# A change to a kernel

A Trainium2 kernel in raw Bass. Each change is traced through the code before it is run; then its result is given, and at the end why.

## The inputs

The reference program's inputs, by name, type and shape:

~~~text
x: float32 [6250, 256]
src: int32 [200000]
dst: int32 [200000]
edge_weight: float32 [200000]
L0_gnn_weight: float32 [256, 256]
L0_gnn_bias: float32 [256]
L0_mix_Wq: float32 [256, 256]
L0_mix_bq: float32 [256]
L0_mix_Wk: float32 [256, 256]
L0_mix_bk: float32 [256]
L0_mix_Wv: float32 [256, 256]
L0_mix_bv: float32 [256]
L0_mix_Wo: float32 [256, 256]
L0_mix_bo: float32 [256]
L0_mix_W1: float32 [256, 1024]
L0_mix_b1: float32 [1024]
L0_mix_W2: float32 [1024, 256]
L0_mix_b2: float32 [256]
L0_mix_ln1_g: float32 [256]
L0_mix_ln1_b: float32 [256]
L0_mix_ln2_g: float32 [256]
L0_mix_ln2_b: float32 [256]
L0_ffn_gamma: float32 [256]
L0_ffn_beta: float32 [256]
L0_ffn_Wr: float32 [256, 8]
L0_ffn_br: float32 [8]
L0_ffn_W1: float32 [8, 256, 512]
L0_ffn_b1: float32 [8, 512]
L0_ffn_W2: float32 [8, 512, 256]
L0_ffn_b2: float32 [8, 256]
~~~

## The kernel

This version passes the check below. Parts that the changes do not touch are left out, as marked.

~~~python
import concourse.bass as bass
from concourse import mybir
from contextlib import ExitStack
F32 = mybir.dt.float32
BF16 = mybir.dt.bfloat16
F16 = mybir.dt.float16
F32R = mybir.dt.float32r
I32 = mybir.dt.int32
I16 = mybir.dt.int16
U32 = mybir.dt.uint32
ALU = mybir.AluOpType
ACT = mybir.ActivationFunctionType
AX = mybir.AxisListType.X
ds = bass.ds
P = 128
N = 6250
NE = 200000
D = 256
KC = D // P
NH = 8
DH = D // NH
FF = 1024
FC = FF // P
E = 8
H = 512
HC = H // P
EPS = 1e-5
NB = -(-N // P)
LASTN = N - (NB - 1) * P
GB = 4
FULL = NB // GB
# ... lines 32 to 77 left out
ZEROS = 400
assert KP * RUN <= DUMP
# ... lines 80 to 85 stand in the diff
    return b * 5 // 6
def kv_at(s):
    return [b for b in range(NB) if kv_step(b) == s]
def local(g, s):
    return s - (BEGIN + g * EVERY)
TOPK = 2
PT = 2 * P
CAP = NB * P + PT
# ... lines 94 to 114 left out
def wait(eng, sem, value, passed=None):
# ... lines 116 to 119 left out
class Chain:
    def __init__(self, eng, sem, passed=None):
        self.eng, self.sem, self.base, self.off, self.k, self.passed = eng, sem, 0, 0, 0, passed
    def __call__(self, ins, apart=False):
        self.k += 1
        ins.then_inc(self.sem, 1)
        (wait_apart if apart else wait)(self.eng, self.sem, self.off + (self.base + self.k), self.passed)
# ... lines 127 to 157 left out
WHOLE = float(1 << 23)
def program(nc, x, src, dst, edge_weight, gnn_w, gnn_b, Wq, bq, Wk, bk, Wv, bv, Wo, bo,
# ... lines 160 to 166 stand in the diff
    with ctx:
        def sem(name):
            return ctx.enter_context(nc.semaphore(name))
        def alloc(stack, name, shape, dt=F32):
            return stack.enter_context(nc.sbuf_tensor(name, shape, dt))
# ... lines 172 to 175 left out
        b1_cols = alloc(ctx, "b1_cols", [P, E, HC])
        ps = [ctx.enter_context(nc.psum_tensor(f"ps{i}", [P, 512], F32)) for i in range(8)]
        early = ExitStack()
        wg_sb = alloc(early, "wg_sb", [P, KC, D])
        wkv_sb = alloc(early, "wkv_sb", [P, KC, 2 * D])
        wq_sb = alloc(early, "wq_sb", [P, KC, D])
        wo_sb = alloc(early, "wo_sb", [P, KC, D])
        w1_sb = alloc(early, "w1_sb", [P, KC, FF])
        w2_sb = alloc(early, "w2_sb", [P, FC, D])
        bkv_b = alloc(early, "bkv_b", [P, 2 * D])
        row_b = alloc(early, "row_b", [P, 7, D])
# ... lines 187 to 194 stand in the diff
        stats = alloc(early, "stats", [P, GB, 6])
        gmv = alloc(early, "gmv", [P, GB, 2])
        grs = alloc(early, "grs", [P, GB])
        fmv = alloc(early, "fmv", [P, GB, 2])
        frs = alloc(early, "frs", [P, GB])
# ... lines 200 to 209 left out
        before = alloc(sorting, "before", [P, DUP, DUP, CH], BF16)
        fresh = alloc(sorting, "fresh", [P, CH, NB + 1])
        k16 = alloc(sorting, "k16", [P, 2])
        zeros = alloc(sorting, "zeros", [P, ZEROS], BF16)
# ... lines 214 to 245 left out
        xn1 = alloc(sorting, "xn1", [P, GB, D])
        xnT1 = alloc(sorting, "xnT1", [P, KC, GB * P])
# ... lines 248 to 261 left out
        rows = [alloc(early, f"rows{h}", [P, HALF, D]) for h in range(ROWS)]
        hot = [alloc(early, f"hot{h}", [P, HALF, P]) for h in range(HOTS)]
# ... lines 264 to 275 stand in the diff
        tmp = qneg[:, :, :].rearrange("p c n -> p (c n)").rearrange("p (t d) -> p t d", d=D)
        fin = alloc(early, "fin", [P, GB, D])
        h1 = alloc(early, "h1", [P, GB, D])
        hT = xnT
        uT = alloc(early, "uT", [P, FC, GB * P])
# ... lines 281 to 283 left out
        vaug = h1[:, :, :].rearrange("p t d -> p (t d)")[:, 0:2 * KC * (P + 4)].rearrange("p (a c e) -> p a c e", a=2, c=KC)
        R = alloc(early, "R", [P, NB + 1, D])
# ... lines 286 to 338 left out
        xb = [work[:, 3 + k, :].rearrange("p (t d) -> p t d", d=D) for k in range(2)]
# ... lines 340 to 342 left out
        mixw_in = sem("mixw_in")
# ... lines 344 to 354 left out
        z_ready = sem("z_ready")
# ... lines 356 to 367 left out
        xn_done = sem("xn_done")
        tr_done = sem("tr_done")
        trc_done = sem("trc_done")
        kv_done = sem("kv_done")
# ... lines 372 to 385 left out
        kvbd_done = sem("kvbd_done")
        iota_done = sem("iota_done")
# ... lines 388 to 410 stand in the diff
        qphi_done = sem("qphi_done")
        att_done = sem("att_done")
        attn_done = sem("attn_done")
        wo_done = sem("wo_done")
        var1_done = sem("var1_done")
        std1_done = sem("std1_done")
        h1_done = sem("h1_done")
        trh_done = sem("trh_done")
        trhc_done = sem("trhc_done")
        ff1_done = sem("ff1_done")
        relu_done = sem("relu_done")
# ... lines 422 to 461 left out
        xb_in = [sem(f"xb_in{k}") for k in range(2)]
# ... lines 463 to 466 left out
        MIXW_DMAS = 18
        LATE_DMAS = 4
        SCAT_ALL = NQ * CH // STREAMS * 16
        STORES = 16 * (FULL + 1)
# ... lines 471 to 478 left out
        def blocks(g):
            return GB if g < FULL else 1
        def stores_before(g, k):
            return 16 * len(range(k, g + 1, 3))
        def sends_before(g, k):
            return sum(16 * TOPK * blocks(n) for n in range(k, g + 1, ZB))
# ... lines 485 to 488 left out
        def _(sp):
# ... lines 490 to 495 left out
            def load_x(to, g, nb, done):
                if nb == GB:
                    sp.dma_start(to[:, :, :], x[ds(g * (GB * P), GB * P), :].rearrange("(t p) d -> p t d", p=P)).then_inc(done, 16)
                else:
                    sp.dma_start(to[0:LASTN, 0, :], x[FULL * GB * P:N, :]).then_inc(done, 16)
            load_x(xin, 0, GB, x_in)
            for w, a in ((wg_sb[:, :, :], gnn_w), (wkv_sb[:, :, 0:D], Wk), (wkv_sb[:, :, D:2 * D], Wv),
                         (wq_sb[:, :, :], Wq), (wo_sb[:, :, :], Wo), (w1_sb[:, :, :], W1), (w2_sb[:, :, :], W2)):
                sp.dma_start(w, a.rearrange("(c p) n -> p c n", p=P)).then_inc(mixw_in, 16)
            for n, a in enumerate((bo, b2, ln1_g, ln1_b, ln2_g, ln2_b, gnn_b)):
                sp.dma_start(row_b[:, n, :], a.partition_broadcast(P)).then_inc(mixw_in, 16)
            sp.dma_start(bkv_b[:, 0:D], bk.partition_broadcast(P)).then_inc(mixw_in, 16)
            sp.dma_start(bkv_b[:, D:2 * D], bv.partition_broadcast(P)).then_inc(mixw_in, 16)
# ... lines 509 to 524 stand in the diff
            table = slots[0:NSLOT, :].rearrange("(g p) c -> p g c", p=P)
            def load_slots(w):
# ... lines 527 to 529 left out
                lo = FIRST if w == 0 else 0
# ... lines 531 to 556 stand in the diff
                sp.dma_start(br_b[:, :], br.partition_broadcast(P)).then_inc(late_in, 16)
# ... lines 558 to 560 left out
            def store_resid(g):
                row = g * (GB * P)
                sp.wait_ge(mix_done, g + 1)
                sp.dma_start(resid[row:row + blocks(g) * P, :].rearrange("(t p) d -> p t d", p=P),
                             fin[:, 0:blocks(g), :]).then_inc(resid_stored, 16)
# ... lines 566 to 588 stand in the diff
                    first_tail_loads()
            store_resid(FULL)
            def store_v(g):
                row = g * (GB * P)
                sp.wait_ge(v_done, g + 1)
                if g < FULL:
                    sp.dma_start(out[row:row + GB * P, :].rearrange("(t p) d -> p t d", p=P),
                                 y[g % 3][:, :, :]).then_inc(v_stored[g % 3], 16)
                else:
# ... lines 598 to 604 stand in the diff
                    sp.wait_ge(v_stored[g % 3], stores_before(g - 3, g % 3))
                    load_rows(y[g % 3], resid, g, y_in[g % 3])
            store_v(0)
            load_xb(2)
            sp.wait_ge(resid_stored, STORES)
# ... lines 610 to 617 left out
            def load_pair(i):
# ... lines 619 to 627 left out
                row = sp.value_load(row_i[0:1, i:i + 1], min_val=0, max_val=E * CAP)
                sp.dma_start(zt[i % RING][:, 0:width(i), :],
                             routed[ds(row, width(i) * P), :].rearrange("(t p) c -> p t c", p=P)).then_inc(zt_in[i % RING], 16)
# ... lines 631 to 646 left out
        def _(pool):
            seq = Chain(pool, pool_seq)
            pool.memset(zeros[:, :], 0.0).then_inc(z_ready, 1)
# ... lines 650 to 654 left out
            pool.iota(blank[:, :, :].rearrange("p t c -> p (t c)").bitcast(I16).rearrange("p (t c) -> p t c", c=RECW)[:, :, RECW - 1],
                      [[1, ZW0 // RECW]], base=0, channel_multiplier=0).then_inc(z_ready, 1)
# ... lines 657 to 702 left out
            pool.wait_ge(sup_stored, STORES)
# ... lines 704 to 773 left out
        def _(pe):
            pe.wait_ge(consts, 1)
            pe.wait_ge(z_ready, 1)
# ... lines 777 to 797 left out
            pe.matmul(counts, lhsT=zeros[:, 0:P], rhs=zeros[:, 0:NB * CH], start=False, stop=True).then_inc(tot_done, 1)
# ... lines 799 to 801 left out
            def transposes(nb, source, banks, done):
                for c in range(KC):
                    for j in range(nb):
                        last = pe.transpose(ps[banks[c]][:, j * P:(j + 1) * P], source[:, j, c * P:(c + 1) * P], ident[:, :])
                last.then_inc(done, 1)
# ... lines 807 to 847 left out
            def products(i, j):
                if j == 0:
                    pe.wait_ge(trc_done, i + 1)
# ... lines 851 to 856 left out
            def turn(i, nb):
                pe.wait_ge(xn_done, i + 1)
                if not (isinstance(i, int) and i == 0):
                    pe.wait_ge(trc_done, i)
# ... lines 861 to 876 left out
            pe.wait_ge(mixw_in, 16 * MIXW_DMAS)
# ... lines 878 to 887 left out
            def sum_half(s):
                h, o = s % ROWS, s % HOTS
                pe.wait_ge(hot_done, s + 1)
                for q in range(UNITS):
# ... lines 892 to 894 left out
                    for t in range(2):
# ... lines 896 to 914 stand in the diff
                n = P if b < NB - 1 else LASTN
# ... lines 916 to 918 left out
                                     rhs=vaug[0:n, b % 2, c, 0:P + 1], start=False, stop=False, skip_group_check=True)
# ... lines 920 to 929 stand in the diff
                T = nb * P
# ... lines 931 to 935 left out
                for hh in range(KC):
                    pe.matmul(ps[6 + hh][:, 0:T], lhsT=kvbd[:, hh, :], rhs=qphi[:, hh, 0:T], start=True, stop=True)
                    last = pe.matmul(ps[4 + hh][:, 0:T], lhsT=ksel[:, hh, :], rhs=qphi[:, hh, 0:T], start=True, stop=True)
# ... lines 939 to 946 left out
            def hidden(n, nb, chunks):
                T = nb * P
                if 0 in chunks:
                    pe.wait_ge(trhc_done, n + 1)
                for f in chunks:
                    if f >= 2:
                        pe.wait_ge(relu_done, n * FC + (f - 1))
                    for c in range(KC):
                        last = pe.matmul(ps[4 + f % 2][:, 0:T], lhsT=w1_sb[:, c, f * P:(f + 1) * P], rhs=hT[:, c, 0:T],
                                         start=(c == 0), stop=(c == KC - 1))
                    last.then_inc(ff1_done, 1)
            def contracted(n, j, nb):
                if j == 0:
                    pe.wait_ge(relu_done, n * FC + FC)
                for f in range(FC):
                    last = pe.matmul(ps[6 + j // 2][:, (j % 2) * D:(j % 2 + 1) * D], lhsT=uT[:, f, j * P:(j + 1) * P],
                                     rhs=w2_sb[:, f, :], start=(f == 0), stop=(f == FC - 1))
# ... lines 964 to 976 stand in the diff
                    accumulate(NB - 1)
                    pe.matmul(ps[7][:, 0:2 * (P + 4)], lhsT=ones[:, :], rhs=nought[:, 0:2 * (P + 4)],
# ... lines 979 to 1008 stand in the diff
                    for j in range(nb):
# ... lines 1010 to 1018 left out
            def ranked(g, nb):
                pe.wait_ge(mask_done, g + 1)
                row = either[:, 0:nb, :].rearrange("p t e -> p (t e)")
                pe.matmul(ps[7][:, 0:nb * E], lhsT=tri_l[:, :], rhs=row, start=True, stop=True)
                pe.matmul(ps[7][:, GB * E:(GB + nb) * E], lhsT=ones[:, :], rhs=row, start=True, stop=True).then_inc(rank_done, 1)
# ... lines 1024 to 1089 left out
        def _(act):
            act.wait_ge(z_ready, 2)
# ... lines 1092 to 1105 left out
            def copy_transposed(n, nb, banks, wait, to, done):
                T = nb * P
                act.wait_ge(wait, n + 1)
                for c in range(KC):
                    last = act.activation(to[:, c, 0:T], ps[banks[c]][:, 0:T], ACT.Copy)
                last.then_inc(done, 1)
# ... lines 1112 to 1128 left out
            def count(q):
                if not (isinstance(q, int) and q == 0):
                    act.wait_ge(t1v_done, q)
                act.activation(nrun[:, :, 1:NB + 1], tally[:, ds(q * CH, CH), :], ACT.Copy,
# ... lines 1133 to 1135 left out
            def take(i, j, nb):
# ... lines 1137 to 1140 left out
                if j == nb - 1:
                    act.wait_ge(sup_read, i * GB + nb)
                    act.dma_start(support[ds(i * (GB * P), nb * P), :].rearrange("(t p) d -> p t d", p=P),
                                  sup_sb[:, 0:nb, :]).then_inc(sup_stored, 16)
            def deviate(i, nb):
# ... lines 1146 to 1151 stand in the diff
                act.wait_ge(moments_done, i * 3 + 1)
                act.activation(fmv[:, 0:nb, 0], total[:, 0, 0:nb], ACT.Copy, scale=1.0 / D)
                act.activation(less_mean[:, 0:nb], total[:, 0, 0:nb], ACT.Copy, scale=-1.0 / D).then_inc(moments_done, 1)
                act.wait_ge(moments_done, i * 3 + 2)
                for j in range(nb):
                    last = act.activation(xn1[:, j, :], xin[:, j, :], ACT.Square, bias=less_mean[:, j:j + 1],
# ... lines 1158 to 1160 left out
                act.activation(frs[:, 0:nb], total[:, 1, 0:nb], ACT.Sqrt, bias=eps_col[:, 0:1], scale=1.0 / D).then_inc(std_done, 1)
            def normalise(i, nb):
                act.wait_ge(scale_done, i + 1)
                if not (isinstance(i, int) and i == 0):
                    act.wait_ge(tr_done, i)
                for j in range(nb):
                    last = act.activation(xn1[:, j, :], xin[:, j, :], ACT.Identity, bias=shift1[:, j:j + 1], scale=frs[:, j:j + 1])
                last.then_inc(xn_done, 1)
            def pair(i, nb, nxt, kept):
                if not (isinstance(i, int) and i == 0):
# ... lines 1171 to 1179 left out
                if nxt:
                    normalise(i + 1, nxt)
# ... lines 1182 to 1187 stand in the diff
            deviate(0, GB)
            normalise(0, GB)
            copy_transposed(0, GB, (4, 7), tr_done, xnT1, trc_done)
# ... lines 1191 to 1204 left out
            def keys(b):
                if b >= 2:
                    act.wait_ge(acc_done, b - 1)
                act.wait_ge(kraw_done, b + 1)
# ... lines 1209 to 1215 stand in the diff
                if s + AHEAD_HOT < STEPS_G:
# ... lines 1217 to 1233 stand in the diff
                            act.activation(qneg[:, hh, 0:nb * P], qneg[:, hh, 0:nb * P], ACT.Exp).then_inc(qexp_done, 1)
# ... lines 1235 to 1242 stand in the diff
            def turned(g):
                T = blocks(g) * P
                act.wait_ge(zt_done, g + 1)
                for c in range(KC):
                    last = act.activation(zT[:, c, 0:T], ps[4 + c][:, 0:T], ACT.Copy)
                last.then_inc(ztc_done, 1)
            def deviation(g):
                nb = blocks(g)
                act.wait_ge(var_t, g + 1)
                act.activation(lrs[:, g % 2, 0:nb], lrs[:, g % 2, 0:nb], ACT.Sqrt).then_inc(std_t, 1)
            def odds(g):
                nb = blocks(g)
# ... lines 1255 to 1285 left out
            def take_up(i):
# ... lines 1287 to 1292 left out
                act.activation(w1_sel[q][:, :], w_all[:, ds(e, 1), 0, :].rearrange("p e n -> p (e n)"), ACT.Copy).then_inc(w1_done, 1)
# ... lines 1294 to 1313 left out
        def _(dve):
# ... lines 1315 to 1337 left out
            def flag(q, k, n, kept=False):
                if not kept:
                    dve.wait_ge(oh_read, n - 1)
                dve.tensor_tensor(out=flagged(q, k, kept),
                                  in0=bkt[:, ds(q * BATCH, BATCH)].rearrange("p (j c) -> p j c", c=CH)[:, :, None, :].to_broadcast([P, JT, NB, CH]),
                                  in1=iota_b[:, None, :, :].to_broadcast([P, JT, NB, CH]), op=ALU.is_equal).then_inc(oh_done, 1)
# ... lines 1344 to 1354 left out
            dve.tensor_tensor(out=gspan[:, 1, :], in0=gspan[:, 0, :], in1=gcount[:, :], op=ALU.subtract).then_inc(gspan_done, 1)
# ... lines 1356 to 1384 left out
            def position(q, k, kept):
# ... lines 1386 to 1389 left out
                dve.scalar_tensor_tensor(out=rank[:, :, :], in0=first[:, :, 0:NB].rearrange("p c b -> p b c"), scalar=float(RUN),
                                         in1=ps[1][:, 0:NB * CH].rearrange("p (b c) -> p b c", c=CH),
                                         op0=ALU.mult, op1=ALU.add).then_inc(t1v_done, 1)
# ... lines 1393 to 1403 left out
                seq(dve.scalar_tensor_tensor(out=low_b[:, :], in0=pos[:, :], scalar=float(HIGHS), in1=high_b[:, :],
                                             op0=ALU.add, op1=ALU.subtract))
            def spread_out(q, k):
# ... lines 1407 to 1409 left out
                seq(dve.tensor_tensor(out=place[:, :, :, :], in0=low3.to_broadcast([P, JT, RUN, CH]),
                                      in1=iota_r[:, None, :, :].to_broadcast([P, JT, RUN, CH]), op=ALU.is_equal))
                dve.tensor_tensor(out=piece[:, :, 0:KP, :], in0=high3.to_broadcast([P, JT, KP, CH]),
                                  in1=iota_k[:, None, :, :].to_broadcast([P, JT, KP, CH]), op=ALU.is_equal)
                dve.tensor_tensor(out=spread[:, :, :, :, :].rearrange("p j r f c -> p (j r) f c"),
                                  in0=place[:, :, :, :].rearrange("p j r c -> p (j r) c")[:, :, None, :].to_broadcast([P, JT * RUN, NF, CH]),
                                  in1=fields[:, ds(q * JT, JT), :, :].rearrange("p j f c -> p j (f c)")[:, :, None, :].to_broadcast([P, JT, RUN, NF * CH]),
                                  op=ALU.mult).then_inc(op_done, 1)
            def moments(source, nb, m, done):
                for j in range(nb):
                    last = dve.bn_stats(out=stats[:, j, :], in_=source[:, j, :])
                seq(last, apart=True)
                for j in range(nb):
                    last = dve.bn_aggr(out=m[:, j, :], in_=stats[:, j, :])
                last.then_inc(done, 1)
# ... lines 1425 to 1432 stand in the diff
                if not kept:
                    flag(i * 2 + 1, 1, i * 2 + (NQ + 1))
# ... lines 1435 to 1444 left out
            dve.wait_ge(mixw_in, 16 * MIXW_DMAS)
# ... lines 1446 to 1452 left out
            def close_keys():
                dve.wait_ge(kvacc_done, 1)
                for c in range(KC):
                    o = c * (P + 4)
                    seq(dve.tensor_copy(out=ksum[:, c:c + 1], in_=ps[7][:, o + P:o + P + 1]))
                    seq(dve.scalar_tensor_tensor(out=kvbd[:, c, :], in0=bkv_b[:, D + c * P:D + (c + 1) * P], scalar=ksum[:, c:c + 1],
                                                 in1=ps[7][:, o:o + P], op0=ALU.mult, op1=ALU.add))
# ... lines 1460 to 1463 left out
            def wide(row, nb):
                return row_b[:, row:row + 1, :].to_broadcast([P, nb, D])
# ... lines 1466 to 1487 left out
            def select(s):
# ... lines 1489 to 1492 left out
                dve.tensor_tensor(out=is_low[h][:, :, :], in0=iota_x[:, :, :],
                                  in1=t_low[a][:, None, col:col + HALF].to_broadcast([P, P, HALF]), op=ALU.is_equal).then_inc(is_low_done, 1)
            def carry_on(s):
# ... lines 1496 to 1498 left out
                for q in range(UNITS):
                    for t in range(2):
                        g = s * HALF + q * 2 + t
                        there = R[:, ds(where[q * 2 + t], 1), :].rearrange("p a d -> p (a d)")
                        if g:
                            dve.wait_ge(carried, g)
# ... lines 1505 to 1519 stand in the diff
            def phi(b):
                dve.wait_ge(kexp_done, b + 1)
                if b >= 2:
# ... lines 1523 to 1541 stand in the diff
                for hh in range(KC):
                    dve.tensor_scalar(out=qneg[:, hh, 0:T], in0=ps[4 + hh][:, 0:T], scalar1=bq_col[:, hh:hh + 1], scalar2=0.0,
                                      op0=ALU.add, op1=ALU.min).then_inc(qneg_done, 1)
                    last = dve.tensor_scalar(out=qphi[:, hh, 0:T], in0=ps[4 + hh][:, 0:T], scalar1=bq_col[:, hh:hh + 1], scalar2=0.0,
                                             op0=ALU.add, op1=ALU.max)
                seq(last)
                for hh in range(KC):
                    dve.wait_ge(qexp_done, n * KC + (hh + 1))
                    last = dve.tensor_tensor(out=qphi[:, hh, 0:T], in0=qphi[:, hh, 0:T], in1=qneg[:, hh, 0:T], op=ALU.add)
                last.then_inc(qphi_done, 1)
            def weigh_heads(n, nb, step):
                T = nb * P
                if step == 0:
                    dve.wait_ge(att_done, n + 1)
                    for hh in range(KC):
                        last = dve.tensor_scalar(out=attnT[:, hh, 0:T], in0=ps[4 + hh][:, 0:T], scalar1=1e-6, scalar2=None, op0=ALU.add)
                    seq(last)
                    dve.reciprocal(out=attnT[:, 0, 0:T], in_=attnT[:, 0, 0:T])
                else:
                    seq(dve.reciprocal(out=attnT[:, 1, 0:T], in_=attnT[:, 1, 0:T]))
                    for hh in range(KC):
                        last = dve.tensor_tensor(out=attnT[:, hh, 0:T], in0=ps[6 + hh][:, 0:T], in1=attnT[:, hh, 0:T], op=ALU.mult)
                    last.then_inc(attn_done, 1)
            def add_halves(nb, to, base, banks):
                for q in range(-(-nb // 2)):
                    w = min(2, nb - 2 * q)
                    last = dve.tensor_tensor(out=to[:, 2 * q:2 * q + w, :], in0=base[:, 2 * q:2 * q + w, :],
                                             in1=ps[banks + q][:, 0:w * D].rearrange("p (t d) -> p t d", d=D), op=ALU.add)
                return last
            def layer_norm(n, nb, t, m, r, std_ready, rows_gb, to):
                dve.wait_ge(std_ready, n + 1)
                seq(dve.reciprocal(out=r[:, 0:nb], in_=r[:, 0:nb]))
                for j in range(nb):
                    last = dve.scalar_tensor_tensor(out=t[:, j, :], in0=t[:, j, :], scalar=m[:, j, 0:1], in1=row_b[:, rows_gb[0], :],
                                                    op0=ALU.subtract, op1=ALU.mult)
                seq(last)
                for j in range(nb):
                    last = dve.scalar_tensor_tensor(out=to[:, j, :], in0=t[:, j, :], scalar=r[:, j:j + 1], in1=row_b[:, rows_gb[1], :],
                                                    op0=ALU.mult, op1=ALU.add)
                return last
            def finish(g, nb):
                seq(layer_norm(g, nb, fin, fmv, frs, std2_done, (4, 5), fin))
                dve.wait_ge(xf_in, g * 16 + 16)
                dve.tensor_tensor(out=fin[:, 0:nb, :], in0=fin[:, 0:nb, :], in1=xf[:, 0:nb, :], op=ALU.add).then_inc(mix_done, 1)
            for s in range(STREAMS):
                dve.wait_ge(scattered[s], SCAT_ALL)
            dve.wait_ge(sup_stored, STORES)
# ... lines 1589 to 1592 left out
            convert(0, FIRST)
# ... lines 1594 to 1600 stand in the diff
                last = dve.tensor_copy(out=dest_i[:, k * w:(k + 1) * w], in_=ps[k][:, 0:w])
            last.then_inc(dest_done, 1)
            dve.wait_ge(dest_done, 1)
            dve.wait_ge(r_zero, 16)
            select(2)
            for s in range(STEPS_G):
# ... lines 1607 to 1609 left out
                if s % WIN == 1 and s // WIN + 1 < NWIN:
# ... lines 1611 to 1618 stand in the diff
                for g in range(FULL + 1):
                    l, nb = local(g, s), blocks(g)
                    if l == 13:
# ... lines 1622 to 1624 left out
                        add_halves(nb, fin, h1, 6).then_inc(fin_read, 1)
# ... lines 1626 to 1640 stand in the diff
                        seq(add_halves(nb, tmp, xn, 4))
                        moments(tmp, nb, gmv, var1_done)
                    if l == 7:
                        layer_norm(g, nb, tmp, gmv, grs, std1_done, (2, 3), h1).then_inc(h1_done, 1)
                    if l == 9:
                        dve.wait_ge(trh_done, g + 1)
                        dve.tensor_tensor(out=h1[:, 0:nb, :], in0=h1[:, 0:nb, :], in1=wide(1, nb), op=ALU.add)
            def read(g):
                k, nb = g % 3, blocks(g)
                dve.wait_ge(xb_in[g % 2], 16 * (g // 2 + 1))
                dve.wait_ge(y_in[k], 16 * (g // 3 + 1))
                base = xb[g % 2]
                seq(dve.tensor_tensor(out=base[:, 0:nb, :], in0=R[:, g * GB:g * GB + nb, :], in1=base[:, 0:nb, :], op=ALU.add))
                dve.scalar_tensor_tensor(out=y[k][:, 0:nb, :], in0=base[:, 0:nb, :], scalar=0.0, in1=y[k][:, 0:nb, :],
                                         op0=ALU.max, op1=ALU.add).then_inc(v_done, 1)
            def spread_of(g):
                k, nb = g % 3, blocks(g)
# ... lines 1658 to 1660 left out
                seq(last, apart=True)
# ... lines 1662 to 1664 left out
                dve.tensor_scalar(out=lrs[:, g % 2, 0:nb], in0=lmv[:, g % 2, 0:nb, 1], scalar1=1.0 + EPS, scalar2=EPS * EPS,
                                  op0=ALU.mult, op1=ALU.add).then_inc(var_t, 1)
# ... lines 1667 to 1681 left out
            def prefer(n):
# ... lines 1683 to 1692 left out
                dve.tensor_tensor(out=gw[:, 0:nb, 0], in0=top[:, 0:nb, 1], in1=top[:, 0:nb, 0], op=ALU.subtract).then_inc(gap_done, 1)
# ... lines 1694 to 1804 left out
            def choose(i):
# ... lines 1806 to 1811 left out
                dve.tensor_copy(out=b1_sel[q][:, :], in_=b1_cols[:, ds(e, 1), :].rearrange("p e f -> p (e f)")).then_inc(picked, 1)
# ... lines 1813 to 1872 left out
~~~

## The check

Each version is built for the chip and then run in the instruction-level simulator with its race detector on. The run must end, and the outputs must be finite and agree with the reference within bounds. A version can fail by a data race, a semaphore race, a deadlock, NaN or inf, wrong values, a read of memory that it has not written, or a refusal by the build. The simulator fills memory that was never written with NaN and refuses most reads of bytes that still belong to an earlier tile. The race detector takes semaphore waits and drains, with what follows from them, as order. Queue order serves between TensorE's matmuls and transposes, except in the row-tile case below; on another engine it does not order a compute instruction's write after an earlier compute instruction's read, whatever the distance. It also counts as data races, when nothing orders them, two engines on one PSUM bank and 32-partition quadrant, reads included; two matmuls from different row tiles of one tiling mode into one bank and quadrant; and two Pool instructions in which different Q7 cores both read or both write the same 16 partitions, the cores being counted from each operand's start partition. A wait on an engine's compute instruction covers its earlier compute instructions. Most reads of SBUF or PSUM bytes last written under another tensor's name are refused, padding included.

## Change 1, to the kernel above

~~~diff
--- before.py
+++ after.py
@@ -80,6 +80,7 @@
 KV_LAST = (NB - 1) * 5 // 6
 BEGIN = KV_LAST + 2
 EVERY = 12
+CHUNKS = {8: range(0, 2), 9: range(2, 5), 10: range(5, FC)}
 LOADED = BEGIN + FULL * EVERY + 12
 assert BEGIN + FULL * EVERY + 16 < STEPS_G
 def kv_step(b):
@@ -160,7 +161,8 @@
             W1, b1, W2, b2, ln1_g, ln1_b, ln2_g, ln2_b, gamma, beta, Wr, br, eW1, eb1, eW2, eb2, out):
     support = nc.dram_tensor("support", (NB * P, D), F32).ap()
     slots = nc.dram_tensor("slots", (NSLOT + STREAMS * DUMP, RECW), BF16).ap()
-    xnb = nc.dram_tensor("xnb", (NB * P, D), F32).ap()
+    xnr = nc.dram_tensor("xnr", (NB * P, D), F32).ap()
+    xnt = nc.dram_tensor("xnt", ((FULL + 1) * P, KC * GB * P), F32).ap()
     resid = nc.dram_tensor("resid", (NB * P, D), F32).ap()
     routed = nc.dram_tensor("routed", (E * CAP + PT, ZW), F32).ap()
     ctx = ExitStack()
@@ -187,8 +189,6 @@
         bq_col = alloc(early, "bq_col", [P, KC])
         b1_col = alloc(early, "b1_col", [P, FC])
         blockones = alloc(early, "blockones", [P, P])
-        mv = alloc(early, "mv", [P, NB, 2])
-        rstd = alloc(early, "rstd", [P, NB])
         kvbd = alloc(early, "kvbd", [P, KC, P])
         ksum = alloc(early, "ksum", [P, KC])
         ksel = alloc(early, "ksel", [P, KC, P])
@@ -264,12 +264,13 @@
         is_low = [alloc(early, f"is_low{h}", [P, P, HALF], BF16) for h in range(2)]
         iota_x = alloc(early, "iota_x", [P, P, HALF], BF16)
         nought = alloc(early, "nought", [P, 2 * (P + 4)])
-        apart = alloc(early, "apart", [P, 432 - E * HC])
-        xa = alloc(early, "xa", [P, GB, D])
+        apart = alloc(early, "apart", [P, 432 - E * HC + 160])
+        qT = alloc(early, "qT", [P, KC, GB * P])
         xf = alloc(early, "xf", [P, GB, D])
         xn = alloc(early, "xn", [P, GB, D])
-        xb2 = alloc(early, "xb2", [P, GB, D])
+        kT1 = alloc(early, "kT1", [P, KC, GB * P])
         xnT = alloc(early, "xnT", [P, KC, GB * P])
+        kT = (xnT, kT1)
         qneg = alloc(early, "qneg", [P, KC, GB * P])
         qphi = alloc(early, "qphi", [P, KC, GB * P])
         attnT = xnT
@@ -388,23 +389,19 @@
         flags_done = sem("flags_done")
         flags_summed = sem("flags_summed")
         dest_done = sem("dest_done")
-        xa_in = sem("xa_in")
+        kt_in = [sem(f"kt_in{k}") for k in range(2)]
+        qt_in = sem("qt_in")
+        xn_in = sem("xn_in")
+        xnr_stored = sem("xnr_stored")
+        xnt_stored = sem("xnt_stored")
         xf_in = sem("xf_in")
         conv_done = sem("conv_done")
         is_low_done = sem("is_low_done")
         hot_done = sem("hot_done")
-        kxn_done = sem("kxn_done")
-        ktr_done = sem("ktr_done")
-        ktrc_done = sem("ktrc_done")
         scale_done = sem("scale_done")
         summed = sem("summed")
         carried = sem("carried")
         r_zero = sem("r_zero")
-        xn2_done = sem("xn2_done")
-        xnb_ready = sem("xnb_ready")
-        xnb_stored = sem("xnb_stored")
-        tr2_done = sem("tr2_done")
-        trc2_done = sem("trc2_done")
         q_done = sem("q_done")
         qneg_done = sem("qneg_done")
         qexp_done = sem("qexp_done")
@@ -509,16 +506,28 @@
             with nc.allow_non_contiguous_dma(reason="bias columns, a few kilobytes"):
                 sp.dma_start(bq_col[:, :], bq.rearrange("(c p) -> p c", p=P)).then_inc(mixw_in, 16)
                 sp.dma_start(b1_col[:, :], b1.rearrange("(c p) -> p c", p=P)).then_inc(mixw_in, 16)
+            def keep_rows(g, nb):
+                sp.dma_start(xnr[ds(g * (GB * P), nb * P), :].rearrange("(t p) d -> p t d", p=P),
+                             xn1[:, 0:nb, :]).then_inc(xnr_stored, 16)
+            def keep_turned(g):
+                sp.wait_ge(trc_done, g + 1)
+                sp.dma_start(xnt[ds(g * P, P), :], xnT1[:, :, :].rearrange("p c n -> p (c n)")).then_inc(xnt_stored, 16)
             with sp.Fori(1, FULL) as g:
                 sp.wait_ge(xn_done, g)
                 load_x(xin, g, GB, x_in)
+                keep_rows(g - 1, GB)
+                keep_turned(g - 1)
             sp.wait_ge(xn_done, FULL)
             load_x(xin, FULL, 1, x_in)
+            keep_rows(FULL - 1, GB)
+            keep_turned(FULL - 1)
+            sp.wait_ge(xn_done, FULL + 1)
+            keep_rows(FULL, 1)
+            keep_turned(FULL)
             sp.wait_ge(op_done, KEPT)
             sp.wait_ge(oh_read, NQ + KEPT)
-            sp.wait_ge(z_ready, 1)
-            sp.dma_start(R[:, :, :].rearrange("p a d -> p (a d)").bitcast(BF16).rearrange("p (a w) -> p a w", w=ZEROS),
-                         zeros[:, None, :].to_broadcast([P, (NB + 1) * D * 2 // ZEROS, ZEROS])).then_inc(r_zero, 16)
+            sp.wait_ge(mixw_in, 16 * MIXW_DMAS)
+            sp.dma_start(R[:, :, :], row_b[:, 6:7, :].to_broadcast([P, NB + 1, D])).then_inc(r_zero, 16)
             for s in range(STREAMS):
                 sp.wait_ge(scattered[s], SCAT_ALL)
             sp.wait_ge(sup_stored, STORES)
@@ -531,26 +540,33 @@
                 sp.dma_start(raws[w % 2][:, lo:n, :], table[:, w * WT + lo:w * WT + n, :]).then_inc(raw_in[w % 2], 16)
             sp.dma_start(raws[0][:, 0:FIRST, :], table[:, 0:FIRST, :]).then_inc(first_in, 16)
             load_slots(0)
-            load_x(xa, 0, GB, xa_in)
+            sp.wait_ge(xnt_stored, STORES)
+            sp.wait_ge(xnr_stored, STORES)
+            def load_turned(to, g, done):
+                T = blocks(g) * P
+                sp.dma_start(to[:, :, 0:T], xnt[g * P:(g + 1) * P, :].rearrange("p (c n) -> p c n", c=KC)[:, :, 0:T]).then_inc(done, 16)
+            load_turned(kT[0], 0, kt_in[0])
+            load_turned(kT[1], 1, kt_in[1])
             load_slots(1)
-            load_x(xf, 0, GB, xf_in)
+            load_turned(qT, 0, qt_in)
             with nc.allow_non_contiguous_dma(reason="bias columns, a few kilobytes"):
                 for e in range(E):
                     sp.dma_start(b1_cols[:, e, :], eb1[e, :].rearrange("(f p) -> p f", p=P)).then_inc(cols_in, 16)
             def load_rows(to, a, g, done):
                 row = g * (GB * P)
                 sp.dma_start(to[:, 0:blocks(g), :], a[row:row + blocks(g) * P, :].rearrange("(t p) d -> p t d", p=P)).then_inc(done, 16)
+            load_rows(xn, xnr, 0, xn_in)
+            load_x(xf, 0, GB, xf_in)
             def load_expert(e):
                 for n, (w, chunks) in enumerate(((eW1, KC), (eW2, HC))):
                     sp.dma_start(w_all[:, e, n, :].rearrange("p (c n) -> p c n", c=chunks),
                                  w[e, :, :].rearrange("(c p) n -> p c n", p=P)).then_inc(weights_in, 16)
             def first_tail_loads():
                 sp.wait_ge(ff2_done, FULL + 1)
-                sp.wait_ge(xnb_stored, STORES)
                 sp.wait_ge(resid_stored, 16 * FULL)
                 for g in range(3):
                     if g < 2:
-                        load_rows(xb[g], xnb, g, xb_in[g])
+                        load_rows(xb[g], xnr, g, xb_in[g])
                     load_rows(y[g], resid, g, y_in[g])
                 for k, a in enumerate((gamma, beta)):
                     sp.dma_start(lrow_b[:, k, :], a.partition_broadcast(P)).then_inc(late_in, 16)
@@ -566,23 +582,19 @@
             for s in range(STEPS_G + 2):
                 for b in kv_at(s):
                     g = b // GB + 1
-                    if b % GB == 0 and g <= FULL:
-                        sp.wait_ge(kxn_done, g)
-                        load_x(xa, g, blocks(g), xa_in)
-                    if b % GB == 0 and g == FULL + 1:
-                        sp.wait_ge(kxn_done, g)
-                        load_x(xa, 0, GB, xa_in)
+                    if b % GB == 0 and 2 <= g <= FULL:
+                        sp.wait_ge(kv_done, (g - 1) * GB)
+                        load_turned(kT[g % 2], g, kt_in[g % 2])
                 if s % WIN == 2 and s // WIN + 2 < NWIN:
                     load_slots(s // WIN + 2)
                 for g in range(FULL + 1):
-                    if local(g, s) == -1:
-                        row = g * (GB * P)
-                        sp.wait_ge(xnb_ready, g + 1)
-                        sp.dma_start(xnb[row:row + blocks(g) * P, :].rearrange("(t p) d -> p t d", p=P),
-                                     xb2[:, 0:blocks(g), :]).then_inc(xnb_stored, 16)
-                        if g < FULL:
-                            load_x(xa, g + 1, blocks(g + 1), xa_in)
-                    if local(g, s) == 18 and g < FULL:
+                    if local(g, s) == 2 and g < FULL:
+                        sp.wait_ge(q_done, g + 1)
+                        load_turned(qT, g + 1, qt_in)
+                    if local(g, s) == 7 and g < FULL:
+                        sp.wait_ge(var1_done, g + 1)
+                        load_rows(xn, xnr, g + 1, xn_in)
+                    if local(g, s) == 21 and g < FULL:
                         store_resid(g)
                         load_x(xf, g + 1, blocks(g + 1), xf_in)
                 if s == LOADED + 1:
@@ -598,7 +610,7 @@
                     sp.dma_start(out[row:N, :], y[g % 3][0:LASTN, 0, :]).then_inc(v_stored[g % 3], 16)
             def load_xb(g):
                 if g <= FULL:
-                    load_rows(xb[g % 2], xnb, g, xb_in[g % 2])
+                    load_rows(xb[g % 2], xnr, g, xb_in[g % 2])
             def load_y(g):
                 if g <= FULL:
                     sp.wait_ge(z_done, g - 2)
@@ -896,19 +908,14 @@
                         last = pe.matmul(ps[q][:, t * D:(t + 1) * D], lhsT=hot[o][:, q * 2 + t, :], rhs=rows[h][:, q * 2 + t, :],
                                          start=True, stop=True)
                     last.then_inc(summed, 1)
-            def turn_keys(g):
-                pe.wait_ge(kxn_done, g + 1)
-                if g:
-                    pe.wait_ge(ktrc_done, g)
-                transposes(blocks(g), xn, (4, 5), ktr_done)
             def key_value(b):
                 g, j = b // GB, b % GB
-                pe.wait_ge(ktrc_done, g + 1)
+                pe.wait_ge(kt_in[g % 2], (g // 2 + 1) * 16)
                 if b:
                     pe.wait_ge(kraw_done, b)
                     pe.wait_ge(v_read, b)
                 for c in range(KC):
-                    last = pe.matmul(ps[6][:, :], lhsT=xnT[:, c, j * P:(j + 1) * P], rhs=wkv_sb[:, c, :],
+                    last = pe.matmul(ps[6][:, :], lhsT=kT[g % 2][:, c, j * P:(j + 1) * P], rhs=wkv_sb[:, c, :],
                                      start=(c == 0), stop=(c == KC - 1))
                 last.then_inc(kv_done, 1)
             def accumulate(b):
@@ -920,10 +927,12 @@
                 last.then_inc(acc_done, 1)
             def query(n, nb):
                 T = nb * P
-                pe.wait_ge(trc2_done, n + 1)
+                pe.wait_ge(qt_in, n * 16 + 16)
+                if n:
+                    pe.wait_ge(relu_done, n * FC)
                 for hh in range(KC):
                     for c in range(KC):
-                        last = pe.matmul(ps[4 + hh][:, 0:T], lhsT=wq_sb[:, c, hh * P:(hh + 1) * P], rhs=xnT[:, c, 0:T],
+                        last = pe.matmul(ps[4 + hh][:, 0:T], lhsT=wq_sb[:, c, hh * P:(hh + 1) * P], rhs=qT[:, c, 0:T],
                                          start=(c == 0), stop=(c == KC - 1))
                 last.then_inc(q_done, 1)
             def attention(n, nb, prev):
@@ -964,13 +973,17 @@
                 if j == nb - 1:
                     last.then_inc(ff2_done, 1)
             pe.matmul(ps[7][:, 0:2 * (P + 4)], lhsT=ones[:, :], rhs=nought[:, 0:2 * (P + 4)], start=True, stop=False)
-            turn_keys(0)
             for s in range(STEPS_G):
+                for g in range(FULL + 1):
+                    l, nb = local(g, s), blocks(g)
+                    if l == 1:
+                        query(g, nb)
+                    if l == 8:
+                        pe.wait_ge(h1_done, g + 1)
+                        transposes(nb, h1, (6, 7), trh_done)
                 sum_half(s)
                 for b in kv_at(s):
                     key_value(b)
-                    if b % GB == GB - 1:
-                        turn_keys(b // GB + 1)
                     if b:
                         accumulate(b - 1)
                 if s == KV_LAST + 1:
@@ -979,30 +992,18 @@
                               start=False, stop=True).then_inc(kvacc_done, 1)
                 for g in range(FULL + 1):
                     l, nb = local(g, s), blocks(g)
-                    if l == 9 or l == 10:
-                        hidden(g, nb, range((l - 9) * 4, (l - 8) * 4))
+                    if l in CHUNKS:
+                        hidden(g, nb, CHUNKS[l])
                     if l == 11:
                         for j in range(min(2, nb)):
                             contracted(g, j, nb)
                     if l == 12:
                         for j in range(2, nb):
                             contracted(g, j, nb)
-                    if l == -1:
-                        pe.wait_ge(xn2_done, g + 1)
-                        if g:
-                            pe.wait_ge(relu_done, g * FC)
-                        else:
-                            pe.wait_ge(ktrc_done, FULL + 1)
-                        transposes(nb, xn, (4, 5), tr2_done)
-                    if l == 0:
-                        query(g, nb)
                     if l == 2:
                         attention(g, nb, g)
                     if l == 5:
                         projected(g, nb)
-                    if l == 8:
-                        pe.wait_ge(h1_done, g + 1)
-                        transposes(nb, h1, (6, 7), trh_done)
             def turned(g, nb):
                 pe.wait_ge(z_done, g + 1)
                 for c in range(KC):
@@ -1146,6 +1147,7 @@
                 act.wait_ge(x_in, i * 16 + 16)
                 if not (isinstance(i, int) and i == 0):
                     act.wait_ge(tr_done, i)
+                    act.wait_ge(xnr_stored, i * 16)
                 for j in range(nb):
                     last = act.activation(xn1[:, j, :], xin[:, j, :], ACT.Copy, accum_out=total[:, 0, j:j + 1])
                 last.then_inc(moments_done, 1)
@@ -1182,6 +1184,7 @@
                 if nb or nxt:
                     count(i * 2 + 2)
                 if nxt:
+                    act.wait_ge(xnt_stored, i * 16 + 16)
                     copy_transposed(i + 1, nxt, (4, 7), tr_done, xnT1, trc_done)
                     take(i + 1, 0, nxt)
             count(0)
@@ -1209,7 +1212,6 @@
                 act.activation(vaug[:, b % 2, :, 0:P], ps[6][:, D:2 * D].rearrange("p (c e) -> p c e", c=KC), ACT.Copy).then_inc(v_read, 1)
                 act.activation(kneg[:, b % 2, :], kraw[:, b % 2, :], ACT.Exp)
                 act.activation(krelu[:, b % 2, :], kraw[:, b % 2, :], ACT.Relu).then_inc(kexp_done, 1)
-            copy_transposed(0, GB, (4, 5), ktr_done, xnT, ktrc_done)
             for s in range(AHEAD_HOT):
                 weigh_edges(s)
             for s in range(STEPS_G):
@@ -1217,17 +1219,15 @@
                     weigh_edges(s + AHEAD_HOT)
                 for b in kv_at(s):
                     keys(b)
-                    if b % GB == GB - 1:
-                        copy_transposed(b // GB + 1, blocks(b // GB + 1), (4, 5), ktr_done, xnT, ktrc_done)
                 for g in range(FULL + 1):
                     l, nb = local(g, s), blocks(g)
-                    if l == 9 or l == 10:
-                        for f in range((l - 9) * 4, (l - 8) * 4):
+                    if l == 8:
+                        copy_transposed(g, nb, (6, 7), trh_done, hT, trhc_done)
+                    if l in CHUNKS:
+                        for f in CHUNKS[l]:
                             act.wait_ge(ff1_done, g * FC + (f + 1))
                             act.activation(uT[:, f, 0:nb * P], ps[4 + f % 2][:, 0:nb * P], ACT.Relu,
                                            bias=b1_col[:, f:f + 1]).then_inc(relu_done, 1)
-                    if l == -1:
-                        copy_transposed(g, nb, (4, 5), tr2_done, xnT, trc2_done)
                     if l == 1:
                         for hh in range(KC):
                             act.wait_ge(qneg_done, g * KC + (hh + 1))
@@ -1235,8 +1235,6 @@
                     if l == 6:
                         act.wait_ge(var1_done, g + 1)
                         act.activation(grs[:, 0:nb], gmv[:, 0:nb, 1], ACT.Sqrt, bias=eps_col[:, 0:1]).then_inc(std1_done, 1)
-                    if l == 8:
-                        copy_transposed(g, nb, (6, 7), trh_done, hT, trhc_done)
                     if l == 14:
                         act.wait_ge(var2_done, g + 1)
                         act.activation(frs[:, 0:nb], fmv[:, 0:nb, 1], ACT.Sqrt, bias=eps_col[:, 0:1]).then_inc(std2_done, 1)
@@ -1425,8 +1423,6 @@
             def normalise(i, nb):
                 dve.wait_ge(std_done, i + 1)
                 seq(dve.reciprocal(out=frs[:, 0:nb], in_=frs[:, 0:nb]))
-                dve.tensor_copy(out=mv[:, ds(i * GB, nb), 0], in_=fmv[:, 0:nb, 0])
-                dve.tensor_copy(out=rstd[:, ds(i * GB, nb)], in_=frs[:, 0:nb])
                 dve.scalar_tensor_tensor(out=shift1[:, 0:nb], in0=fmv[:, 0:nb, 0], scalar=-1.0, in1=frs[:, 0:nb],
                                          op0=ALU.mult, op1=ALU.mult).then_inc(scale_done, 1)
             def pair(i, nb, nxt, kept):
@@ -1505,15 +1501,6 @@
                         if t == 0:
                             dve.wait_ge(summed, s * UNITS + q + 1)
                         dve.tensor_tensor(out=there, in0=there, in1=ps[q][:, t * D:(t + 1) * D], op=ALU.add).then_inc(carried, 1)
-            def widen_keys(g):
-                dve.wait_ge(xa_in, g * 16 + 16)
-                if g:
-                    dve.wait_ge(ktr_done, g)
-                for j in range(blocks(g)):
-                    b = g * GB + j
-                    last = dve.tensor_scalar(out=xn[:, j, :], in0=xa[:, j, :], scalar1=mv[:, b, 0:1], scalar2=rstd[:, b:b + 1],
-                                             op0=ALU.subtract, op1=ALU.mult)
-                last.then_inc(kxn_done, 1)
             def keys(b):
                 dve.wait_ge(kv_done, b + 1)
                 dve.tensor_tensor(out=kraw[:, b % 2, :], in0=ps[6][:, 0:D], in1=bkv_b[:, 0:D], op=ALU.add).then_inc(kraw_done, 1)
@@ -1523,19 +1510,6 @@
                     dve.wait_ge(acc_done, b - 1)
                 dve.scalar_tensor_tensor(out=kphi[:, b % 2, :], in0=kneg[:, b % 2, :], scalar=1.0, in1=krelu[:, b % 2, :],
                                          op0=ALU.min, op1=ALU.add).then_inc(kphi_done, 1)
-            def widen(n, nb):
-                dve.wait_ge(xa_in, (FULL + 1 + n) * 16 + 16)
-                if n == 0:
-                    dve.wait_ge(ktr_done, FULL + 1)
-                for j in range(nb):
-                    b = n * GB + j
-                    last = dve.tensor_scalar(out=xn[:, j, :], in0=xa[:, j, :], scalar1=mv[:, b, 0:1], scalar2=rstd[:, b:b + 1],
-                                             op0=ALU.subtract, op1=ALU.mult)
-                last.then_inc(xn2_done, 1)
-                dve.wait_ge(xn2_done, n + 1)
-                if n:
-                    dve.wait_ge(xnb_stored, n * 16)
-                dve.tensor_tensor(out=xb2[:, 0:nb, :], in0=xn[:, 0:nb, :], in1=wide(6, nb), op=ALU.add).then_inc(xnb_ready, 1)
             def queries(n, nb):
                 T = nb * P
                 dve.wait_ge(q_done, n + 1)
@@ -1594,7 +1568,6 @@
             dve.tensor_scalar(out=gflags[0:NB, :], in0=iota_g[0:NB, :], scalar1=gcol[0:NB, 0:1],
                               scalar2=None, op0=ALU.is_ge).then_inc(flags_done, 1)
             dve.memset(vaug[:, :, :, P:P + 1], 1.0)
-            widen_keys(0)
             dve.wait_ge(flags_summed, 1)
             for k in range(NPART):
                 w = NG // NPART
@@ -1611,8 +1584,6 @@
                     convert(s // WIN + 1)
                 for b in kv_at(s):
                     keys(b)
-                    if b % GB == 0 and b // GB < FULL:
-                        widen_keys(b // GB + 1)
                     phi(b)
                 if s == KV_LAST + 1:
                     close_keys()
@@ -1626,15 +1597,14 @@
                     if l == 14:
                         dve.wait_ge(fin_read, g + 1)
                         moments(fin, nb, fmv, var2_done)
-                    if l == (17 if g < FULL else 16):
+                    if l == (20 if g < FULL else 16):
                         finish(g, nb)
-                    if l == -2:
-                        widen(g, nb)
                     if l == 1:
                         queries(g, nb)
                     if l in (3, 4):
                         weigh_heads(g, nb, l - 3)
                     if l == 5:
+                        dve.wait_ge(xn_in, g * 16 + 16)
                         seq(dve.tensor_tensor(out=xn[:, 0:nb, :], in0=xn[:, 0:nb, :], in1=wide(0, nb), op=ALU.add))
                     if l == 6:
                         dve.wait_ge(wo_done, g + 1)
~~~

### Trace

1. Hunks in order.
- `CHUNKS` splits the eight `hidden` chunks over l = 8, 9, 10.
- DRAM `xnb` goes. `xnr` (rows) and `xnt` (turned, 13*128 rows) come.
- `mv` and `rstd` go and `apart` grows by 160 words. `xa` becomes `qT`, `xb2` becomes `kT1`, and `kT = (xnT, kT1)`.
- New semaphores are `kt_in[2]`, `qt_in`, `xn_in`, `xnr_stored`, `xnt_stored`. The `kxn`, `ktr`, `ktrc`, `xn2`, `xnb`, `tr2`, `trc2` and `xa_in` ones go.
- SP stores `xn1` and `xnT1`, fills `R` from `row_b[:, 6]`, and loads `kT`, `qT`, `xn`. The residual store moves to l = 21.
- PE: `turn_keys` goes, `query` moves to l = 1 and the h1 transposes move ahead of `sum_half`.
- ACT gains two waits and loses three `copy_transposed` calls. DVE loses `widen_keys` and `widen`, and `finish` moves to l = 20.

2. Constants: NB = 49, FULL = 12, LASTN = 106, FC = 8, KV_LAST = 40, BEGIN = 42, STORES = 208.

3. Space. Per partition `mv` was 392 B and `rstd` 196 B; rounded to 32 B they are 416 + 224 = 640 B, and `apart` gains 160*4 = 640 B. `qT` and `kT1` are 2*512*4 = 4096 B, the size of `xa` and `xb2`. There is no net growth, and everything after `apart` keeps its address.

4. Can `xn1` be overwritten while `keep_rows` reads it? ACT `deviate(i)` now has `act.wait_ge(xnr_stored, i * 16)` before its first write of `xn1`. For i = 1 it needs store 0, which SP issues after `xn_done` 1. For i = 12 it needs 192, stores 0..11. `normalise(i)` follows on ACT behind the same wait.

5. `xnT1` is rewritten by `copy_transposed(i + 1)` after `xnt_stored, i * 16 + 16`, so copy 12 needs 192. SP issues store i after `trc_done` i+1. Is there a cycle? Copy 1 needs store 0, which needs `trc_done` 1 from copy 0, issued before any pair. `deviate(1)` needs x_in 32, loaded before the stores in the same SP trip. Nothing circles. Each stored semaphore has one DMA outstanding: store i+1 needs `xn_done` i+2 or `trc_done` i+2, which lie behind the wait for store i.

6. Partial last group. `keep_rows(FULL, 1)` stores 128 rows of `xn1`; rows 106..127 come from older finite `xin` bytes. `keep_turned(FULL)` stores all 512 columns, of which 128 are fresh and the rest are group 11's. All are written. `load_turned` for group 12 reads only 0:128.

7. DRAM order: SP waits `xnt_stored` and `xnr_stored` at 208 before the first `load_turned`, and every later read of either tensor is issued by SP after those full counts. That meets the Trainium skill's rule in "DMA: Bandwidth & Descriptors" that a dependent DMA must wait for the full completion count.

8. `kT` slots. Groups 0 and 1 are preloaded. At b = 4 SP takes g = 2, waits `kv_done` 4 (blocks 0..3 done) and refills `kT[0]`. At b = 44, g = 12 waits 44. PE needs `(g // 2 + 1) * 16`: g = 0 gives 16, g = 7 gives 64 (loads 1, 3, 5, 7), g = 12 gives 112 (seven even loads). Counts agree. `attnT` and `hT` alias `xnT`; DVE first writes it at s = 45, after `kv_done` 49.

9. Does bank 6 lose a guard for `key_value(0)`? The old chain ran through DVE and ACT. Now `kt_in` follows SP's waits on `scattered`, `sup_stored`, `xnt_stored`; `sum_half(0)` also waits `hot_done`. Support reads of PSUM precede `sup_stored`. Lines 892 to 894 are left out, so their waits are not judged.

10. `query(n)` writes banks 4 and 5 at l = 1. For n > 0 `relu_done, n * FC` says ACT drained all chunks of n-1. DVE's bank 4/5 reads for n-1 precede `h1_done`, which PE waited for. For n = 0, s = 43, PE has already followed DVE and ACT through `kphi_done`. `qT`: load g+1 waits `q_done` g+1, and the consumer waits n*16+16.

11. `xn`: DVE waits `xn_in` g*16+16 at l = 5 and reads it last at l = 6 in `add_halves(nb, tmp, xn, 4)`. `var1_done` comes later on DVE, and SP reloads after `var1_done` g+1. Ordered.

12. The moved transposes at l = 8 wait `h1_done`, sent by DVE at l = 7 one step earlier, so PE waits on nothing of its own step. Banks 6 and 7: `attn_done` covers their attention readers, and contraction n-1 was read at l = 1. ACT copies at l = 8, `hidden` waits `trhc_done`, and chunk f waits relu n*8+f-1: f = 2 needs 1, f = 5 needs 4. ACT runs the same `CHUNKS`, so each bank is drained before reuse. DVE's h1 update at l = 9 still waits `trh_done`.

13. `finish` at l = 20 reads `fin`, `fmv`, `frs`. Their next writers are at l = 25 and 26 of the same group. SP stores at l = 21 after `mix_done`. For g = 11 the store falls at s = 195, before the tail loads at 199, which need `resid_stored` 192. Group 12 finishes at s = 202 with `xf` loaded at 195.

14. `R`: the source `row_b` is covered by the new `mixw_in` wait, and the step-0 source is a permitted broadcast. Each row starts at gnn_b; `read` adds `R + xb` with xb now without bias. The sum matches the old one. The tail no longer needs `xnb_stored`, since `xb2` is gone and the tail reads `xnr`, whose stores SP has already waited for at 208.

15. Do early tiles overlay `xn1` or `xnT1` while the last stores read them? DVE passes on `sup_stored` without `xnr_stored`, and `R` and `raws[0]` are written before SP waits for the stores. `R` is written once `xn_done` FULL and the kept flags are released, while ACT was still writing `xn1` for group 12 in the passing code, so `R` lay clear of both. `R` has moved 640 B relative to the sorting tiles if those are allocated after `mv`; most of lines 200 to 261 are left out, so that margin stays open. `kT`, `qT` and `xn` are loaded after both stores. For DVE's conversion tiles, `vaug`, `rows` and `hot` the addresses are not printed.

16. Forecast: every printed chain closes in counts, banks and buffers. The riskiest access is the last SP read of `xn1` and `xnT1` beside overlaid early tiles. For SP's new loads it is closed by `sp.wait_ge(xnt_stored, STORES)` and `sp.wait_ge(xnr_stored, STORES)`; for the other engines only unseen addresses decide. A pass is expected, with a data race as the main alternative.

Verdict before the run: it passes the check (chance of passing: 66 in 100).

### Result

The version passed the check. It also gave the right result on a Trainium2 chip.

## Why change 1 passed

A near version failed with a data race:

~~~text
RaceCondition: Single-core race (core 0)
WRITE(xn1) without proper synchronization with prior op READ(xn1) that updates xnr_stored to 16, but this WRITE only waited on xnr_stored >= 0. The prior op is SDMA packets on HWDGE queue of SP (qSPDynamicHW) engines 0,1,2,3,4,5,6,7,8,9,10,11,12,13,14,15 (#26 on engine 0).
Prior Instruction I-99 :  SP DMACopy out=[dt.float32@xnr_set:R[SP_tmp_97][[256, 128], [32768, 4], [1, 256]], R64[SP_bcreg1_lo:SP_bcreg1_hi]] in=[dt.float32@xn1_set:[[1024, 128], [256, 4], [1, 256]], R64[SP_bcreg1_lo:SP_bcreg1_hi]] queue=qSPDynamicHW mode=Copy oob_is_err=True cce_op=AluOpType.bypass single_packet=False ant_dge_precooked=True  update:S[xnr_stored]+=16
[cut]
~~~

From that version to this one:

~~~diff
--- before.py
+++ after.py
@@ -1148,4 +1148,5 @@
                 if not (isinstance(i, int) and i == 0):
                     act.wait_ge(tr_done, i)
+                    act.wait_ge(xnr_stored, i * 16)
                 for j in range(nb):
                     last = act.activation(xn1[:, j, :], xin[:, j, :], ACT.Copy, accum_out=total[:, 0, j:j + 1])
@@ -1165,5 +1166,4 @@
                 if not (isinstance(i, int) and i == 0):
                     act.wait_ge(tr_done, i)
-                    act.wait_ge(xnr_stored, i * 16)
                 for j in range(nb):
                     last = act.activation(xn1[:, j, :], xin[:, j, :], ACT.Identity, bias=shift1[:, j:j + 1], scale=frs[:, j:j + 1])
~~~

The easiest place to break is `xn1`. `keep_rows` makes SP read it by DMA for the new tensor `xnr`, while ACT writes it in three passes per group: `deviate` uses it as the output of its Copy and Square passes, and `normalise` writes the final rows. ACT's old wait, `act.wait_ge(tr_done, i)`, covers only the PE transposes, not that DMA.

This version puts `act.wait_ge(xnr_stored, i * 16)` in `deviate`, before the first Copy. For group 1 that is 16, the full count of store 0; for group 12 it is 192. The later write in `normalise` follows on the same engine.

The near version had the same wait only in `normalise`. Its message reports a WRITE of `xn1` against SP's DMA read, with `xnr_stored` waited only to 0 where the DMA updates it to 16. The writing instruction is cut off; it is likely the `accum_out` Copy in `deviate`, the first write of `xn1` for the next group.

The deciding rule fits the message: the write must be ordered after the DMA's completion, here by a wait on its semaphore `xnr_stored`. The DMA skill page gives the count: only the full 16 means that the transfer has finished on all its engines. The store cannot deadlock ACT, since SP issues it after `xn_done` of its own group and waits on nothing later.

The trace in hindsight. The forecast was right. Step 4 decided it: it placed the wait before the first write of `xn1` in `deviate` and counted 16 and 192 correctly. Its remark that `normalise` follows `deviate` on ACT rests partly on left-out lines of `pair`.

Step 16 ranked the overlay of early tiles on `xn1` and `xnT1` as the riskiest place, whereas the near run shows the scratch write in `deviate` to be the sharper one. Step 15 left the overlay open because the addresses are not printed; the pass settles that the checker finds no race there. Step 9 left the waits inside `sum_half` open, and the pass closes that for the checker as well. The right result on the chip is separate evidence.

To carry over. When a new DMA reads a buffer that a compute engine reuses, find the first write of the next round, scratch outputs beside an `accum_out` included, and check that the wait for the DMA's full count stands before that write and not only before the final one.
